# A change to a kernel

A Trainium2 kernel in raw Bass. Each change is traced through the code before it is run; then its result is given, and at the end why.

## The inputs

From the reference program:

~~~python
kernel_name = 'mk_xattn_ffn_d2_seqx_r4_d69b72'
~~~

The reference program's inputs, by name, type and shape:

~~~text
x: float32 [2, 512, 1024]
ctx_4096: float32 [2, 1024, 1024]
mask_SxS2_bk0: bool [512, 1024]
L0_xattn_w_q: float32 [1024, 1024]
L0_xattn_w_k: float32 [256, 1024]
L0_xattn_w_v: float32 [256, 1024]
L0_xattn_w_out: float32 [1024, 1024]
L0_ffn_W_base: float32 [1024, 1024]
L0_ffn_b_base: float32 [1024]
L0_ffn_enc0: float32 [32, 1024]
L0_ffn_enc1: float32 [8, 1024]
L0_ffn_coefs0: float32 [3, 1024, 32]
L0_ffn_coefs1: float32 [3, 1024, 8]
L0_ffn_mask0: bool [3, 1024, 32]
L0_ffn_mask1: bool [3, 1024, 8]
L1_xattn_x1_scale: float32 [1]
L1_xattn_x1_zp: float32 [1]
L1_xattn_x2_scale: float32 [1]
L1_xattn_x2_zp: float32 [1]
L1_ffn_W_res: float32 [16, 1024]
L1_ffn_W_pre: float32 [4, 1024]
L1_ffn_W_post: float32 [4, 1024]
L1_ffn_H_res_base: float32 [4, 4]
L1_ffn_H_pre_base: float32 [4]
L1_ffn_H_post_base: float32 [4]
L1_ffn_gate: float32 [1]
L1_ffn_W_branch: float32 [256, 256]
~~~

## The kernel

This version passes the check below. Parts that the changes do not touch are left out, as marked.

~~~python
from contextlib import ExitStack
import numpy as np
import concourse.bass as bass
import concourse.mybir as mybir
F32 = mybir.dt.float32
F32R = mybir.dt.float32r
BF16 = mybir.dt.bfloat16
U8 = mybir.dt.uint8
ALU = mybir.AluOpType
ACT = mybir.ActivationFunctionType
AX = mybir.AxisListType
ds = bass.ds
P = 128
B, S, D = 2, 512, 1024
# ... lines 15 to 17 left out
KT = D // P
HEADS, GROUPS, DH = 32, 8, 32
HPG = HEADS // GROUPS
BG = B * GROUPS
KVT = GROUPS * DH // P
QT = S // P
NK = S2 // P
HALF = 512
# ... lines 26 to 42 left out
class Handover:
    def __init__(self, nc, right, stack):
        self.XS = right.enter_context(nc.sbuf_tensor("XS", [P, NT, D], F32, side="right"))
        self.XTh = right.enter_context(nc.sbuf_tensor("XTh", [P, KT, TOK], F32R, side="right"))
        self.Qs = self.XTh[:, 0:4, :].rearrange("p (u a) (b q) -> p u (a b) q", u=2, q=S)
        self.Ks = self.XTh[:, 4:6, :]
        self.Vs = self.XTh[:, 6, 0:2 * NK * DH].bitcast(F32).rearrange("p (u k d) -> p u k d", u=2, k=NK)
        self.mk8 = self.XS[:, NT - 1, :].bitcast(U8).rearrange("p (t k) -> p t k", t=QT)
        self.stored = [stack.enter_context(nc.semaphore(f"h_st{u}")) for u in range(2)]
        self.v_stored = stack.enter_context(nc.semaphore("h_vst"))
        self.q2_stored = [stack.enter_context(nc.semaphore(f"h_q2s{u}")) for u in range(2)]
        self.qkv_in = [stack.enter_context(nc.semaphore(f"h_qkv{u}")) for u in range(2)]
        self.mask_in = stack.enter_context(nc.semaphore("h_mask"))
# ... lines 56 to 65 left out
def stage_a(nc, ident, hand, x, ctx_in, ctxT, mask, w_q, w_k, w_v, quant, QHd, QLd, KHd, KLd, Vd, Q2d):
    with ExitStack() as stack:
        def sb(name, shape, dt=F32):
            return stack.enter_context(nc.sbuf_tensor(name, shape, dt))
        def sem(name):
            return stack.enter_context(nc.semaphore(name))
# ... lines 72 to 92 left out
        psM = stack.enter_context(nc.psum_tensor("a_psM", [P, 4, HALF], F32))
        setup = sem("a_setup")
# ... lines 95 to 116 left out
        stored, v_stored, q2_stored = hand.stored, hand.v_stored, hand.q2_stored
# ... lines 118 to 140 left out
        def _(sp):
# ... lines 142 to 162 left out
            def store(m):
                sp.wait_ge(mm_free, m + 1 + 4)
                src, r = weights(m // 2)
                if src is w_q:
                    row = slice(r * P + m % 2 * (GROUPS * P), r * P + m % 2 * (GROUPS * P) + P)
                    hi_dst, lo_dst = (d.rearrange("a r q -> (a r) q")[row, :] for d in (QHd, QLd))
                else:
                    b = int(m >= M_K1)
                    rows = slice(b * GROUPS * DH + r * P, b * GROUPS * DH + (r + 1) * P)
                    cols = slice(m % 2 * HALF, (m % 2 + 1) * HALF)
                    hi_dst, lo_dst = KHd[rows, cols], KLd[rows, cols]
                sp.dma_start(hi_dst, oh[:, m % 2, :].bitcast(F32)).then_inc(stored[m % 2], 16)
                sp.dma_start(lo_dst, ol[:, m % 2, :].bitcast(F32)).then_inc(stored[m % 2], 16)
# ... lines 176 to 196 left out
            sp.dma_start(hand.mk8, mask.rearrange("(t p) k -> p t k", p=P)).then_inc(hand.mask_in, 16)
# ... lines 198 to 213 left out
            for u in range(2):
                sp.wait_ge(stored[u], 32 * (KVT + KT))
# ... lines 216 to 235 left out
        def _(pe):
# ... lines 237 to 283 left out
            pe.wait_ge(setup, 3)
# ... lines 285 to 304 left out
        def _(act):
# ... lines 306 to 323 left out
            def store_hi(m):
                i = store_index(m)
                act.wait_ge(mm_done, m + 1)
                if i >= 2:
                    act.wait_ge(stored[m % 2], 32 * (i // 2))
# ... lines 329 to 335 left out
            act.wait_ge(setup, 3)
# ... lines 337 to 369 left out
        def _(dve):
# ... lines 371 to 391 left out
            def norm_scales(t):
                c = slice(t, t + 1)
                dve.wait_ge(std_ready, t + 1)
                dve.reciprocal(rstd[:, c], sd[:, c]).then_inc(inverse, 1)
                dve.wait_ge(inverse, t + 1)
                dve.scalar_tensor_tensor(out=nmr[:, c], in0=mv[:, t, 0:1], scalar=-1.0, in1=rstd[:, c],
                                         op0=ALU.mult, op1=ALU.mult).then_inc(scales_ready, 1)
# ... lines 399 to 404 left out
            def keep_product(m):
                b = int(m >= M_V1)
                dve.wait_ge(mm_done, m + 1)
                dve.tensor_copy(vT[b][:, m % 2 * HALF:(m % 2 + 1) * HALF], psM[:, m % 4, :]).then_inc(mm_free, 1)
            def keep_values(i):
# ... lines 410 to 413 left out
                dve.tensor_copy(vst[:, gs, :, :].rearrange("p g k d -> p k g d"),
                                psT[:, i % 2, :, :].rearrange("p k (g d) -> p k g d", g=HPG)).then_inc(v_kept, 1)
# ... lines 416 to 459 left out
            dve.reciprocal(qinv[:], qs[:, 0:1]).then_inc(par_ready, 1)
# ... lines 461 to 489 left out
        def _(pool):
            identity(pool, ident, setup)
            pool.memset(eps[:], LN_EPS).then_inc(setup, 1)
            pool.dma_start(qs[:, 0:1], quant[2].partition_broadcast(P)).then_inc(par, 16)
            pool.dma_start(qs[:, 1:2], quant[3].partition_broadcast(P)).then_inc(par, 16)
            for t in range(NT):
# ... lines 496 to 498 left out
                pool.tensor_scalar(xn[:, t % 2, :], XS[:, t, :], rstd[:, t:t + 1], nmr[:, t:t + 1],
                                   ALU.mult, ALU.add).then_inc(xn_ready, 1)
            pool.wait_ge(par_ready, 1)
            for c in range(2 * NK):
                pool.wait_ge(q_in[c % 2], 16 * (c // 2 + 1))
# ... lines 504 to 510 stand in the diff
        def sem(name):
            return stack.enter_context(nc.semaphore(name))
        STEPS = QT * HPG
        BODY = 2 * STEPS
        UNIT = 2 * HPG
        UQ = 2 * P
# ... lines 517 to 535 stand in the diff
        qkv_in = hand.qkv_in
        scored = sem("b_scored")
# ... lines 538 to 550 stand in the diff
            return slice(k // HPG % 2 * P, (k // HPG % 2 + 1) * P)
        @block.sync
        def _(sp):
            def store(bg, u):
                sp.wait_ge(AO_ready, bg + 1)
                sp.dma_start(AOd[ds(bg, 1)].rearrange("a p q -> p (a q)"), AOs[:, u, :]).then_inc(stored[u], 16)
            start_early_loads(sp)
            for u in range(2):
                sp.wait_ge(hand.stored[u], 32 * (KT + B * KVT))
                sp.wait_ge(hand.q2_stored[u], 16 * NK)
            sp.wait_ge(hand.v_stored, 16 * B)
            with sp.Fori(0, BG // 2 - 1) as it:
                for u in range(2):
                    sp.wait_ge(scored, it * BODY + (u + 1) * STEPS)
                    hand.load_scores(sp, QHd, QLd, KHd, KLd, it * 2 + (u + 2), u)
                    sp.wait_ge(weighed, (it * 2 + (u + 1)) * (STEPS // UNIT))
                    hand.load_values(sp, Vd, it * 2 + (u + 2), u)
                    store(it * 2 + u, u)
            sp.wait_ge(stored[0], 16 * (GROUPS // 2))
# ... lines 570 to 579 stand in the diff
                u, j = divmod(k, STEPS)
                qt, h = divmod(j, HPG)
                if j == 0:
                    pe.wait_ge(qkv_in[u], (it + 1) * (16 * QKV_DMAS))
                for n in range(2):
                    last = pe.matmul(psS[:, k % 2, n * HALF:(n + 1) * HALF], Qs[:, u, h, qt * P:(qt + 1) * P],
                                     Ks[:, u, n * HALF:(n + 1) * HALF], start=True, stop=True)
                last.then_inc(scored, 1)
            def weigh(it, k, first=False):
                u, unit, kt = (k // UNIT - 1) // 2 % 2, k // UNIT - 1, k % UNIT
                if kt == 0:
                    pe.wait_ge(kept[0], it * BODY + k)
                    pe.wait_ge(kept[1], it * BODY + k)
                    if unit % 2 == 0 and not first:
                        pe.wait_ge(AO_ready, it * 2 + (u - 1))
                cols = slice(unit % 2 * UQ, (unit % 2 + 1) * UQ)
                for h in range(HPG):
                    last = pe.matmul(psO[h * DH:(h + 1) * DH, u, cols], Vs[:, u, kt, :], PT[:, unit % 2, kt, h, :],
                                     start=(kt == 0), stop=(kt == NK - 1))
                if kt == NK - 1:
                    last.then_inc(weighed, 1)
            def spread_rec(bg, u):
                pe.wait_ge(rec_ready, bg + 1)
                pe.wait_ge(O_kept, bg + 1)
                for qt in range(QT):
                    for h in range(HPG):
                        one = rec[:, u, qt * HPG + h:qt * HPG + h + 1].to_broadcast([P, DH])
                        last = pe.matmul(psO[h * DH:(h + 1) * DH, u, qt * P:(qt + 1) * P], one, ident[:],
                                         start=True, stop=True)
                last.then_inc(spread, 1)
            def body(it, first=False, last=False):
                for k in range(BODY):
                    u, j = divmod(k, STEPS)
# ... lines 613 to 618 left out
                    pe.wait_ge(probs, it * BODY + (k + 1))
                    for f in range(2):
                        if f == 1 and not (first and k < UNIT):
                            weigh(it, k, first)
                        if not (first and k == 0):
                            pe.wait_ge(kept[f], it * BODY + k)
                        for kt in range(NK)[PARTS[f]]:
                            last_t = pe.transpose(psT[:, kt, :], Pr[:, k % PR, kt * P:(kt + 1) * P], ident[:])
                        last_t.then_inc(turned[f], 1)
                        if f == 0 and j == UNIT + 3 and not (first and u == 0):
                            spread_rec(it * 2 + (u - 1), 1 - u)
            score(0, 0)
            score(0, 1)
            body(0, first=True)
# ... lines 633 to 641 stand in the diff
                if first and k == PR - 1:
                    act.wait_ge(mbias_rest, QT - 1)
                act.wait_ge(masked, it * BODY + (k + 1))
                if not (first and k < PR):
                    act.wait_ge(turned[1], it * BODY + (k + 1 - PR))
                u, j = divmod(k, STEPS)
                if j == 0 and not first:
                    act.wait_ge(rec_ready, it * 2 + (u - 1))
                act.activation(Pr[:, k % PR, :], Sc[:, k % 4, :], ACT.Exp, bias=mins[:, k % 4:k % 4 + 1], scale=-1.0,
                               accum_out=sums[:, u, j:j + 1]).then_inc(probs, 1)
            def keep(it, k, first=False):
                act.wait_ge(turned[0], it * BODY + (k + 1))
                if not (first and k < 2 * UNIT):
                    if k % UNIT == 0:
                        act.wait_ge(weighed, it * (BODY // UNIT) + (k // UNIT - 1))
                act.copy(PT[:, (k // UNIT) % 2, PARTS[0], k % HPG, queries(k)], psT[:, PARTS[0], :]).then_inc(kept[0], 1)
            def keep_O(bg, u, first=False):
                act.wait_ge(weighed, (bg + 1) * (STEPS // UNIT))
                if not first:
                    act.wait_ge(AO_ready, bg)
                act.copy(Os[:], psO[:, u, :]).then_inc(O_kept, 1)
            def body(it, first=False, last=False):
                for k in range(BODY):
                    u, j = divmod(k, STEPS)
# ... lines 666 to 670 left out
                    if not (first and u == 0):
                        if j == UNIT:
                            keep_O(it * 2 + (u - 1), 1 - u, first and u == 1)
            exponentials(0, 0, True)
            body(0, first=True)
# ... lines 676 to 682 stand in the diff
                dve.wait_ge(scored, it * BODY + (k + 1))
                if not (first and k < 4):
                    dve.wait_ge(probs, it * BODY + (k - 3))
                qt = (k % STEPS) // HPG
                if first and qt and k == qt * HPG:
                    dve.wait_ge(mbias_rest, qt)
                dve.sem_inc(waited, 1)
                dve.tensor_tensor_reduce(out=Sc[:, k % 4, :], in0=psS[:, k % 2, :], in1=mbias[:, qt, :], scale=1.0,
                                         scalar=3.4e38, op0=ALU.add, op1=ALU.min,
                                         accum_out=mins[:, k % 4:k % 4 + 1]).then_inc(masked, 1)
            def keep(it, k, first=False):
                dve.wait_ge(turned[1], it * BODY + (k + 1))
                if not (first and k < 2 * UNIT):
                    if k % UNIT == 0:
                        dve.wait_ge(weighed, it * (BODY // UNIT) + (k // UNIT - 1))
                dve.tensor_copy(PT[:, (k // UNIT) % 2, PARTS[1], k % HPG, queries(k)], psT[:, PARTS[1], :]
                                ).then_inc(kept[1], 1)
            def reciprocals(bg, u):
                dve.wait_ge(probs, (bg + 1) * STEPS)
                dve.reciprocal(rec[:, u, :], sums[:, u, :]).then_inc(rec_ready, 1)
            def normalise(bg, u, stores):
                dve.wait_ge(spread, bg + 1)
                dve.wait_ge(O_kept, bg + 1)
                if stores is not None:
                    dve.wait_ge(stored[u], stores)
                dve.tensor_tensor(AOs[:, u, :], psO[:, u, :], Os[:], ALU.mult).then_inc(AO_ready, 1)
            def body(it, first=False, last=False):
                for k in range(BODY):
                    u, j = divmod(k, STEPS)
# ... lines 712 to 716 left out
                    if not (first and u == 0):
                        if j == 0:
                            reciprocals(it * 2 + (u - 1), 1 - u)
                        if j == UNIT + 5:
                            normalise(it * 2 + (u - 1), 1 - u, None if first else it * 16)
            dve.sem_inc(stored[1], 16)
            dve.wait_ge(hand.mask_in, 16)
            dve.tensor_scalar(mbias[:, 0, :], mk8[:, 0, :], -MASKED, MASKED, ALU.mult, ALU.add).then_inc(mbias_first, 1)
            dve.wait_ge(mbias_first, 1)
            mask_min(0, 0, True)
            mask_min(0, 1, True)
            body(0, first=True)
# ... lines 729 to 736 stand in the diff
            for qt in range(1, QT):
                pool.tensor_scalar(mbias[:, qt, :], mk8[:, qt, :], -MASKED, MASKED, ALU.mult, ALU.add
                                   ).then_inc(mbias_rest, 1)
class EarlyLoads:
    def __init__(self, nc, stack, XR):
        self.XR = XR
        self.src = stack.enter_context(nc.sbuf_tensor("c_src", [P, 2, D], F32))
        self.wst = stack.enter_context(nc.sbuf_tensor("c_wst", [P, 2, D], F32))
        self.wo_in = [stack.enter_context(nc.semaphore(f"c_wo{h}")) for h in range(2)]
        self.w_in = [stack.enter_context(nc.semaphore(f"c_w{u}")) for u in range(2)]
        self.ao_in = [stack.enter_context(nc.semaphore(f"c_ao{u}")) for u in range(2)]
    def start(self, sp, w_out, W_base):
        for h in range(2):
            ks = slice(h * (KT // 2), (h + 1) * (KT // 2))
            sp.dma_start(self.XR[:, ks, :], w_out[h * (D // 2):(h + 1) * (D // 2), :].rearrange(
                "(k p) n -> p k n", p=P)).then_inc(self.wo_in[h], 16)
        for u in range(2):
            sp.dma_start(self.wst[:, u, :], W_base[u * P:(u + 1) * P, :]).then_inc(self.w_in[u], 16)
    def load_attention(self, sp, AOd, t):
        b, qt = divmod(t, QT)
        sp.dma_start(self.src[:, t % 2, :].rearrange("p (g n) -> p g n", g=GROUPS),
# ... lines 758 to 765 stand in the diff
        self.q2_in = [stack.enter_context(nc.semaphore(f"d_q2in{b}")) for b in range(B)]
    def start(self, sp, quant, Q2d):
        for i in range(4):
            sp.dma_start(self.par[:, i:i + 1], quant[i].partition_broadcast(P)).then_inc(self.par_in, 16)
        for b in range(B):
# ... lines 771 to 789 stand in the diff
        Et = sb("c_Et", [3 * RANK, 2, P], F32R)
        st = sb("c_st", [P, 12])
# ... lines 792 to 799 stand in the diff
        T_step = sem("c_Tstep")
        T_split = sem("c_Tsplit")
        stacks_in = sem("c_stacks")
# ... lines 803 to 806 left out
        wo_in, w_in, ao_in = early.wo_in, early.w_in, early.ao_in
# ... lines 808 to 826 left out
        part, enc = lowr[:, 0, :], lowr[:, 2, :]
        c0 = part[:, 0:EXP * KT * R0].rearrange("p (e n) -> p e n", e=EXP)
        c1 = part[:, EXP * KT * R0:EXP * KT * RANK].rearrange("p (e n) -> p e n", e=EXP)
        m_bytes = lowr[:, 1, 0:2 * P].bitcast(U8)
        m0 = m_bytes[:, 0:EXP * KT * R0].rearrange("p (e n) -> p e n", e=EXP)
        m1 = m_bytes[:, EXP * KT * R0:EXP * KT * RANK].rearrange("p (e n) -> p e n", e=EXP)
        ws = lowr[:, 3, 0:KT * RANK].rearrange("p (t r) -> p t r", t=KT)
# ... lines 834 to 839 stand in the diff
        LAST = NT - 1
        assert sorted([*MID.values(), *END.values()]) == list(range(NT - 1)) and max(END) == LAST - 2
        MID[LAST - 1] = NT - 1
        def row_tile(weights, t):
# ... lines 844 to 849 stand in the diff
                sp.dma_start(c1[:, e, :], coefs1[e].rearrange("(p t) r -> p (t r)", t=KT)).then_inc(low_in, 16)
                sp.dma_start(m0[:, e, :], mask0[e].rearrange("(p t) r -> p (t r)", t=KT)).then_inc(low_in, 16)
# ... lines 852 to 857 stand in the diff
            sp.dma_start(XR[:, 0, :], x[0:P, :]).then_inc(x_in[0], 16)
            sp.dma_start(XR[:, 1:NT, :], x[P:TOK, :].rearrange("(t p) n -> p t n", p=P)).then_inc(x_in[1], 16)
            sp.wait_ge(op_split, 2)
            early.load_attention(sp, AOd, 3)
# ... lines 862 to 866 left out
            def load_base(t):
                if t + 2 < NT:
                    sp.wait_ge(we_split, t + 1)
                    sp.dma_start(wst[:, t % 2, :], W_base[(t + 2) * P:(t + 3) * P, :]).then_inc(w_in[t % 2], 16)
# ... lines 871 to 876 stand in the diff
                if i in MID:
                    load_base(MID[i])
            sp.wait_ge(we_split, NT)
            sp.dma_start(wst[:, 0, :], b_base.partition_broadcast(P)).then_inc(bias_in, 16)
            sp.wait_ge(mm_done, NT + 2)
            late.start(sp, quant, Q2d)
        @block.tensor
        def _(pe):
            def turn(dst_slot, rows, done):
                for k in range(KT):
                    last = pe.transpose(psT[:, dst_slot, k, :], rows[:, k * P:(k + 1) * P], ident[:])
                last.then_inc(done, 1)
            def layer(n, u, w_hi, w_lo, count):
# ... lines 890 to 893 left out
                for k in range(KT):
                    for i, (a, w) in enumerate(((Lh, w_hi), (Lh, w_lo), (Ll, w_hi))):
                        last = pe.matmul(psM[:, u, cols], a[:, u, k, :], w[:, k, cols],
# ... lines 897 to 899 left out
            def first_layer():
                pe.wait_ge(op_split, 1)
                for k in range(KT):
                    pe.wait_ge(wo_split, k + 1)
                    for i, (a, w) in enumerate(((Lh, WOh), (Lh, WOl), (Ll, WOh))):
                        for n in range(2):
# ... lines 906 to 911 stand in the diff
                pe.wait_ge(low, 5)
                for t in range(KT):
                    for n in range(2):
                        cols = slice(n * HALF, (n + 1) * HALF)
                        last = pe.matmul(psT[64 * n:64 * n + RANK, 0].rearrange("p k n -> p (k n)")[:, cols],
                                         ws[:, t, :], fr[:, t, cols], start=(t == 0), stop=(t == KT - 1))
                last.then_inc(T_done, 1)
            def update(t):
                pe.wait_ge(Et_ready, t + 1)
                pe.wait_ge(w_added, t)
                for n in range(2):
                    cols = slice(n * (KT // 2), (n + 1) * (KT // 2))
# ... lines 924 to 929 stand in the diff
                if t in MID:
                    update(MID[t])
# ... lines 932 to 935 left out
                layer(1, t % 2, WOh, WOl, t + 1)
# ... lines 937 to 950 left out
            with pe.Fori(0, NT // 2 - 1) as j:
                ffn_body(j, False)
# ... lines 953 to 959 stand in the diff
                act.activation(Lh[:, t % 2, :, :].rearrange("p k n -> p (k n)"), src[:, t % 2, :], ACT.Copy
                               ).then_inc(op_hi, 1)
# ... lines 962 to 967 left out
            def norm_hi(u, count, mm_count):
                act.wait_ge(xn_turned, count)
                act.wait_ge(mm_done, mm_count)
                act.activation(Lh[:, u, :, :], psT[:, 0, :, :], ACT.Copy).then_inc(op_hi, 1)
# ... lines 972 to 976 left out
                act.activation(row_tile(WEh, t), wst[:, t % 2, :], ACT.Copy).then_inc(we_hi, 1)
            attention_hi(0)
# ... lines 979 to 985 stand in the diff
                if i - 1 in END:
                    weights_hi(END[i - 1])
# ... lines 988 to 1015 left out
        def _(dve):
# ... lines 1017 to 1021 left out
            def coefficients():
                dve.wait_ge(low_in, 16 * LOW_DMAS)
                dve.tensor_tensor(c0, c0, m0, ALU.mult)
                dve.tensor_tensor(c1, c1, m1, ALU.mult).then_inc(low, 1)
# ... lines 1026 to 1038 left out
            def residual(t, u, tiles_before):
# ... lines 1040 to 1043 left out
                dve.tensor_tensor(row, row, psM[:, u, :], ALU.add).then_inc(added, 1)
# ... lines 1045 to 1052 left out
                dve.reciprocal(rstd[:, ds(t, 1)], sd[:]).then_inc(ln, 1)
                dve.wait_ge(ln, t * 3 + (3 * tiles_before + 3))
                dve.scalar_tensor_tensor(out=nmr[:, ds(t, 1)], in0=mv[:, 0:1], scalar=-1.0, in1=rstd[:, ds(t, 1)],
                                         op0=ALU.mult, op1=ALU.mult).then_inc(norm_par, 1)
# ... lines 1057 to 1064 left out
                    encoder_columns(t + 2)
            def weights_lo(t):
                lo_part(row_tile(WEl, t), wst[:, t % 2, :], row_tile(WEh, t), we_hi, t + 1, we_split)
# ... lines 1068 to 1074 stand in the diff
                if i - 1 in END:
                    add_update(END[i - 1])
                residual(i - 1, (i - 1) % 2, 0)
# ... lines 1078 to 1098 left out
                    residual(t, u, NT)
            with dve.Fori(0, NT // 2 - 1) as j:
                ffn_body(j, False)
# ... lines 1102 to 1107 stand in the diff
                row = XR[:, ds(t, 1), :].rearrange("p a n -> p (a n)")
                pool.wait_ge(normed, t + 1)
                pool.tensor_tensor(row, row, wst[:, 0, :], ALU.add).then_inc(biased, 1)
def stage_d(nc, ident, XR, rstd, nmr, late):
    with ExitStack() as stack:
        def sb(name, shape, dt=F32):
            return stack.enter_context(nc.sbuf_tensor(name, shape, dt))
        def sem(name):
            return stack.enter_context(nc.semaphore(name))
        identb = sb("d_identb", [P, P], BF16)
        onesb = sb("d_ones", [P, P], BF16)
        q2, par, q2_in, par_in = late.q2, late.par, late.q2_in, late.par_in
# ... lines 1120 to 1136 left out
        psM = stack.enter_context(nc.psum_tensor("d_psM", [P, 2, D], F32))
        setup = sem("d_setup")
# ... lines 1139 to 1145 left out
        offset = sem("d_offset")
        turned = sem("d_turned")
        kept = sem("d_kept")
# ... lines 1149 to 1157 left out
        def tiles(engine, body, new_batch=None):
# ... lines 1159 to 1169 left out
        def _(pe):
            pe.wait_ge(setup, 2)
# ... lines 1172 to 1176 left out
            def column_sums(b):
                pe.wait_ge(q2_in[b], 16)
                if b:
                    pe.wait_ge(resid, b * QT + 2)
# ... lines 1181 to 1186 left out
                if b == 0:
                    pe.wait_ge(offset, 1)
                    turn(0)
                pe.wait_ge(col_ready, b + 1)
            def body(t, u, b, left):
                if left > 1:
                    pe.wait_ge(offset, t + 2)
                    pe.wait_ge(kept, t + 1)
                    turn(1 - u)
                pe.wait_ge(kept, t + 2)
# ... lines 1197 to 1205 left out
        def _(act):
            act.wait_ge(setup, 1)
# ... lines 1208 to 1214 left out
            def keep(t, u):
                act.wait_ge(turned, t + 1)
                act.wait_ge(mm_done, t + 1)
                act.copy(q1T[:, u, :, :], psB[:, u, :, :]).then_inc(kept, 1)
            def take_off(t, u):
# ... lines 1220 to 1223 left out
                act.activation(q1[:, u, :], y[:, u, :], ACT.Copy, bias=-(ROUND + QMID),
                               accum_out=rowsum[:, u:u + 1]).then_inc(offset, 1)
# ... lines 1226 to 1228 left out
            act.wait_ge(offset, 1)
# ... lines 1230 to 1243 left out
        def _(dve):
            dve.sem_inc(kept, 1)
            dve.sem_inc(mm_done, 2)
            dve.sem_inc(resid, 2)
            dve.tensor_copy(identb[:], ident[:]).then_inc(identb_ready, 1)
            dve.wait_ge(par_in, 64)
            dve.reciprocal(inv1[:], par[:, 0:1]).then_inc(par_step, 1)
            dve.tensor_tensor(s12[:], par[:, 0:1], par[:, 2:3], ALU.mult).then_inc(par_step, 1)
            dve.tensor_scalar(dd[:], par[:, 1:4:2], -1.0, QMID, ALU.mult, ALU.add).then_inc(par_step, 1)
            dve.wait_ge(par_step, 3)
            dve.tensor_scalar(sd12[:], dd[:], s12[:, 0:1], None, ALU.mult).then_inc(par_step, 1)
            dve.wait_ge(par_step, 4)
            dve.tensor_scalar(kdd[:], sd12[:, 0:1], dd[:, 1:2], float(D), ALU.mult, ALU.mult).then_inc(par_step, 1)
# ... lines 1257 to 1267 left out
            def combine(t, u):
# ... lines 1269 to 1281 left out
                dve.reciprocal(rstd[:, ds(t, 1)], sd[:]).then_inc(ln, 1)
                dve.wait_ge(ln, t * 3 + 3)
                dve.scalar_tensor_tensor(out=nmr[:, ds(t, 1)], in0=mv[:, 0:1], scalar=-1.0, in1=rstd[:, ds(t, 1)],
                                         op0=ALU.mult, op1=ALU.mult).then_inc(norm_par, 1)
# ... lines 1286 to 1291 left out
        def _(pool):
            pool.memset(eps[:], LN_EPS).then_inc(setup, 1)
            pool.memset(onesb[:], 1.0).then_inc(setup, 1)
            pool.wait_ge(par_step, 5)
            def body(t, u, b, left):
                row = XR[:, ds(t, 1), :].rearrange("p a n -> p (a n)")
                pool.wait_ge(offset, t + 1)
# ... lines 1299 to 1304 left out
                pool.tensor_tensor(row, row, rowterm[:, u:u + 1].to_broadcast([P, D]), ALU.add).then_inc(corrected, 1)
            tiles(pool, body)
def stage_e(nc, ident, XR, rstd, nmr, W_res, W_pre, W_post, H_res_base, H_pre_base, H_post_base, gate, W_branch, out):
    with ExitStack() as stack:
        def sb(name, shape, dt=F32):
            return stack.enter_context(nc.sbuf_tensor(name, shape, dt))
        def sem(name):
            return stack.enter_context(nc.semaphore(name))
# ... lines 1313 to 1365 left out
        setup = sem("e_setup")
# ... lines 1367 to 1374 left out
        kept = sem("e_kept")
# ... lines 1376 to 1392 left out
        spread = sem("e_spread")
# ... lines 1394 to 1414 left out
        def _(pe):
# ... lines 1416 to 1419 left out
            def turn(t):
                pe.wait_ge(normed, t + 1)
                if t >= 1:
                    pe.wait_ge(kept, t + 1)
# ... lines 1424 to 1426 left out
            def logits(b):
                pe.wait_ge(kept, 2 + (b + 1) * BT)
# ... lines 1429 to 1464 left out
            with pe.Fori(0, NT // 2) as j:
                for u in range(2):
                    t = j * 2 + u
                    pe.wait_ge(spread, t + 1)
# ... lines 1469 to 1476 left out
        def _(act):
# ... lines 1478 to 1486 left out
            act.wait_ge(setup, 2)
# ... lines 1488 to 1504 left out
            def post(t, u):
                act.wait_ge(pre_turned, t + 3)
                act.wait_ge(branch, t + 1)
                act.copy(xpT[:, u, :, :], psP[:, u, :, :]).then_inc(pre_kept, 1)
# ... lines 1509 to 1528 left out
            with act.Fori(0, NT // 2) as j:
                for u in range(2):
# ... lines 1531 to 1537 left out
                    last.then_inc(spread, 1)
        @block.vector
        def _(dve):
# ... lines 1541 to 1549 left out
            dve.memset(wT[:, :, NL:PAD], 0.0).then_inc(kept, 1)
            dve.wait_ge(turned, 1)
            dve.tensor_copy(wT[:, :, 0:NL], psT[:, 1, :, 0:NL]).then_inc(kept, 1)
            def keep(t):
                dve.wait_ge(turned, t + 2)
                dve.tensor_copy(xT[:, :, t * P:(t + 1) * P], psT[:, t % 2, :, :]).then_inc(kept, 1)
# ... lines 1556 to 1566 left out
            def square(t):
                dve.tensor_tensor_reduce(out=junk_dve[:, t % 2, :], in0=XN[:, t, :], in1=XN[:, t, :], scale=1.0, scalar=0.0,
                                         op0=ALU.mult, op1=ALU.add, accum_out=ss[:, t:t + 1]).then_inc(squared_dve, 1)
# ... lines 1570 to 1578 left out
            dve.reciprocal(rr[:], rms[:]).then_inc(rms_step, 1)
# ... lines 1580 to 1582 left out
            dve.reciprocal(gp[:], gp[:]).then_inc(gate_step, 1)
            dve.wait_ge(gate_step, 3)
            dve.tensor_scalar(gt[:], gp[:], -1.0, 1.0, ALU.mult, ALU.add).then_inc(gate_step, 1)
            dve.wait_ge(gate_step, 4)
            dve.wait_ge(setup, 4)
            dve.tensor_scalar(gi[:], gi[:], gt[:, 0:1], None, ALU.mult).then_inc(gate_step, 1)
# ... lines 1589 to 1594 left out
            dve.tensor_tensor(LG[:], LG[:], over(rr[:], NL), ALU.mult).then_inc(lg, 1)
            dve.wait_ge(lg, 1)
            dve.wait_ge(par_in, 80)
            dve.tensor_tensor(LG[:], LG[:], base[:].unsqueeze(1).to_broadcast([P, NT, NL]), ALU.add).then_inc(lg, 1)
# ... lines 1599 to 1604 left out
            dve.tensor_scalar(Zf, LG[:, :, 0:NR], 1.0 / SINK_TAU, None, ALU.mult).then_inc(lg, 1)
# ... lines 1606 to 1609 left out
            dve.reciprocal(hinv[:], hs[:]).then_inc(soft_step, 1)
            dve.wait_ge(soft_step, 2)
            dve.tensor_tensor(hv, hv, over(hinv[:], STREAMS), ALU.mult).then_inc(lg, 1)
# ... lines 1613 to 1626 left out
            dve.reciprocal(ra[:], zx[:]).then_inc(lg, 1)
            dve.wait_ge(lg, 12)
            dve.tensor_scalar(ra[:], ra[:], float(np.exp(-LIFT / 2)), None, ALU.mult).then_inc(lg, 1)
# ... lines 1630 to 1633 left out
            def times(n, axis, factor, out, src):
                for c, g in groups:
                    f = factor[:, g, :].unsqueeze(axis).to_broadcast([P, g.stop - g.start, STREAMS, STREAMS])
                    dve.wait_ge(chain, n + c)
                    dve.tensor_tensor(out[:, g], src[:, g], f, ALU.mult).then_inc(chain, 1)
            def inverse_sum(n, out, how):
# ... lines 1640 to 1642 left out
                for c, g in groups:
                    dve.wait_ge(chain, n + (CHAINS + c))
                    dve.reciprocal(out[:, g, :], zx[:, g, :]).then_inc(chain, 1)
# ... lines 1646 to 1662 left out
            for c, g in groups:
                dve.wait_ge(chain, n + CHAINS + c)
                dve.tensor_scalar(cb[:, g, :], cb[:, g, :], float(np.exp(LIFT)), None, ALU.mult).then_inc(chain, 1)
# ... lines 1666 to 1676 left out
            dve.scalar_tensor_tensor(out=Hv, in0=Tf, scalar=gp[:, 0:1],
                                     in1=gi[:].rearrange("p i j -> p (i j)").unsqueeze(1).to_broadcast([P, NT, NR]),
                                     op0=ALU.mult, op1=ALU.add).then_inc(sink, 1)
            dve.wait_ge(sink, 1)
            def mix(t, before):
# ... lines 1682 to 1684 left out
                for n in range(STREAMS):
                    for i in range(2):
# ... lines 1687 to 1690 left out
                        dve.scalar_tensor_tensor(out=r, in0=xn[:, n * CH:(n + 1) * CH],
                                                 scalar=H[:, ds(t, 1), ij:ij + 1].rearrange("p a n -> p (a n)"),
                                                 in1=r, op0=ALU.mult, op1=ALU.add).then_inc(mixed, 1)
# ... lines 1694 to 1706 left out
        def _(pool):
            pool.memset(eps[:], RMS_EPS).then_inc(setup, 1)
            pool.memset(lift[:], LIFT).then_inc(setup, 1)
            pool.memset(gi[:], 0.0).then_inc(setup, 1)
            pool.wait_ge(setup, 3)
            pool.affine_select(out=gi[:], in_=gi[:], compare_op=ALU.not_equal, fill=1.0, base=0,
                               pattern=[[-1, STREAMS], [1, STREAMS]], channel_multiplier=0).then_inc(setup, 1)
# ... lines 1714 to 1738 left out
def program(nc, x, ctx_in, ctxT, mask, w_q, w_k, w_v, w_out, W_base, b_base, enc0, enc1, coefs0, coefs1, mask0, mask1,
            s1, z1, s2, z2, W_res, W_pre, W_post, H_res_base, H_pre_base, H_post_base, gate, W_branch, fourier, out):
    def scratch(name, shape, dt):
        return nc.dram_tensor(name, shape, dt, kind="Internal").ap()
    QHd, QLd = (scratch(n, [BG, P, S], F32) for n in ("QHd", "QLd"))
    KHd, KLd = (scratch(n, [BG * DH, S2], F32) for n in ("KHd", "KLd"))
    Vd = scratch("Vd", [BG, P, NK * DH], F32)
    Q2d = scratch("Q2d", [B * S2, D], BF16)
    AOd = scratch("AOd", [BG, P, S], F32)
    quant = (s1, z1, s2, z2)
    with nc.sbuf_tensor("ident", [P, P], F32) as ident, ExitStack() as right, ExitStack() as sems:
        hand = Handover(nc, right, sems)
        stage_a(nc, ident, hand, x, ctx_in, ctxT, mask, w_q, w_k, w_v, quant, QHd, QLd, KHd, KLd, Vd, Q2d)
        with nc.sbuf_tensor("XR", [P, NT, D], F32) as XR, nc.sbuf_tensor("rstd", [P, NT], F32) as rstd, \
# ... lines 1753 to 1763 stand in the diff
def kernel(**inputs):
    import concourse.bacc as bacc
    from concourse.bass_utils import run_bass_kernel_spmd
# ... lines 1767 to 1785 left out
    args = [nc.dram_tensor(name, list(a.shape), mybir.dt.from_np(a.dtype), kind="ExternalInput").ap()
# ... lines 1787 to 1791 left out
~~~

## The check

Each version is built for the chip and then run in the instruction-level simulator with its race detector on. The run must end, and the outputs must be finite and agree with the reference within bounds. A version can fail by a data race, a semaphore race, a deadlock, NaN or inf, wrong values, a read of memory that it has not written, or a refusal by the build. The simulator fills memory that was never written with NaN and refuses most reads of bytes that still belong to an earlier tile.

## Change 1, to the kernel above

~~~diff
--- before.py
+++ after.py
@@ -504,7 +504,54 @@
                 pool.wait_ge(q_step, c * 2 + 1)
                 pool.tensor_scalar(qy[:, c % 2, :], cst[:, c % 2, :], qinv[:, 0:1], qs[:, 1:2], ALU.mult, ALU.add
                                    ).then_inc(q_scaled, 1)
-def stage_b(nc, ident, hand, QHd, QLd, KHd, KLd, Vd, AOd, early, start_early_loads):
+class LastUnit:
+    def __init__(self, stack, nc):
+        def sem(name):
+            return stack.enter_context(nc.semaphore(name))
+        self.kept = [sem(f"b_kept{f}") for f in range(2)]
+        self.weighed = sem("b_weighed")
+        self.rec_ready = sem("b_rec")
+        self.spread_done = sem("b_spread")
+        self.O_kept = sem("b_Okept")
+        self.AO_ready = sem("b_AO")
+        self.stored = [sem(f"b_stored{u}") for u in range(2)]
+    def take(self, PT, Vs, rec, sums, Os, AOs, psO):
+        self.PT, self.Vs, self.rec, self.sums, self.Os, self.AOs, self.psO = PT, Vs, rec, sums, Os, AOs, psO
+    def weigh(self, pe):
+        STEPS, UQ = QT * HPG, 2 * P
+        for f in range(2):
+            pe.wait_ge(self.kept[f], BG * STEPS)
+        for kt in range(NK):
+            for h in range(HPG):
+                last = pe.matmul(self.psO[h * DH:(h + 1) * DH, 1, UQ:2 * UQ], self.Vs[:, 1, kt, :],
+                                 self.PT[:, 1, kt, h, :], start=(kt == 0), stop=(kt == NK - 1))
+        last.then_inc(self.weighed, 1)
+    def spread(self, pe, ident):
+        pe.wait_ge(self.rec_ready, BG)
+        pe.wait_ge(self.O_kept, BG)
+        for qt in range(QT):
+            for h in range(HPG):
+                one = self.rec[:, 1, qt * HPG + h:qt * HPG + h + 1].to_broadcast([P, DH])
+                last = pe.matmul(self.psO[h * DH:(h + 1) * DH, 1, qt * P:(qt + 1) * P], one, ident[:],
+                                 start=True, stop=True)
+        last.then_inc(self.spread_done, 1)
+    def keep_O(self, act):
+        act.wait_ge(self.weighed, BG * 2)
+        act.wait_ge(self.AO_ready, BG - 1)
+        act.copy(self.Os[:], self.psO[:, 1, :]).then_inc(self.O_kept, 1)
+    def reciprocals(self, dve):
+        dve.reciprocal(self.rec[:, 1, :], self.sums[:, 1, :]).then_inc(self.rec_ready, 1)
+    def normalise(self, dve):
+        dve.wait_ge(self.spread_done, BG)
+        dve.wait_ge(self.stored[1], 16 * (BG // 2))
+        dve.tensor_tensor(self.AOs[:, 1, :], self.psO[:, 1, :], self.Os[:], ALU.mult).then_inc(self.AO_ready, 1)
+    def store(self, sp, AOd):
+        sp.wait_ge(self.AO_ready, BG)
+        sp.dma_start(AOd[BG - 1], self.AOs[:, 1, :]).then_inc(self.stored[1], 16)
+    def wait_stores(self, engine):
+        engine.wait_ge(self.stored[0], 16 * (BG // 2))
+        engine.wait_ge(self.stored[1], 16 * (BG // 2) + 16)
+def stage_b(nc, ident, hand, QHd, QLd, KHd, KLd, Vd, AOd, early, start_early_loads, end):
     with ExitStack() as stack:
         def sb(name, shape, dt=F32):
             return stack.enter_context(nc.sbuf_tensor(name, shape, dt))
@@ -517,19 +564,20 @@
         assert UNIT == NK
         PR = 4
         PARTS = (slice(0, NK // 2), slice(NK // 2, NK))
+        mins = sb("b_mins", [P, 4])
+        sums = sb("b_sums", [P, 2, STEPS])
+        rec = sb("b_rec", [P, 2, STEPS])
+        Os = sb("b_Os", [P, S])
+        AOs = sb("b_AOs", [P, 2, S])
         mbias = sb("b_mbias", [P, QT, S2], BF16)
         Qs, Ks, Vs, mk8 = hand.Qs, hand.Ks, hand.Vs, hand.mk8
         Sc = hand.XS[:, 0:4, :]
         Pr = hand.XS[:, 4:4 + PR, :]
         PT = sb("b_PT", [P, 2, NK, HPG, UQ])
-        mins = sb("b_mins", [P, 4])
-        sums = sb("b_sums", [P, 2, STEPS])
-        rec = sb("b_rec", [P, 2, STEPS])
-        Os = sb("b_Os", [P, S])
-        AOs = sb("b_AOs", [P, 2, S])
         psS = stack.enter_context(nc.psum_tensor("b_psS", [P, 2, S2], F32))
         psT = stack.enter_context(nc.psum_tensor("b_psT", [P, NK, P], F32))
         psO = stack.enter_context(nc.psum_tensor("b_psO", [P, 2, S], F32))
+        end.take(PT, Vs, rec, sums, Os, AOs, psO)
         mbias_first = sem("b_mbias_first")
         mbias_rest = sem("b_mbias_rest")
         waited = sem("b_waited")
@@ -538,13 +586,8 @@
         masked = sem("b_masked")
         probs = sem("b_probs")
         turned = [sem(f"b_turned{f}") for f in range(2)]
-        kept = [sem(f"b_kept{f}") for f in range(2)]
-        weighed = sem("b_weighed")
-        rec_ready = sem("b_rec")
-        spread = sem("b_spread")
-        O_kept = sem("b_Okept")
-        AO_ready = sem("b_AO")
-        stored = [sem(f"b_stored{u}") for u in range(2)]
+        kept, weighed, rec_ready, spread, O_kept = end.kept, end.weighed, end.rec_ready, end.spread_done, end.O_kept
+        AO_ready, stored = end.AO_ready, end.stored
         block = stack.enter_context(nc.Block())
         QKV_DMAS = 9
         def queries(k):
@@ -570,10 +613,7 @@
             sp.wait_ge(stored[1], 16 * (GROUPS // 2) + 16)
             for t in range(2):
                 early.load_attention(sp, AOd, t)
-            for u in range(2):
-                store(BG - 2 + u, u)
-            sp.wait_ge(stored[0], 16 * (BG // 2))
-            sp.wait_ge(stored[1], 16 * (BG // 2) + 16)
+            store(BG - 2, 0)
         @block.tensor
         def _(pe):
             def score(it, k):
@@ -633,9 +673,6 @@
             with pe.Fori(1, BG // 2 - 1) as it:
                 body(it)
             body(BG // 2 - 1, last=True)
-            for k in range(UNIT):
-                weigh(BG // 2, k)
-            spread_rec(BG - 1, 1)
         @block.scalar
         def _(act):
             def exponentials(it, k, first=False):
@@ -676,7 +713,6 @@
             with act.Fori(1, BG // 2 - 1) as it:
                 body(it)
             body(BG // 2 - 1, last=True)
-            keep_O(BG - 1, 1)
         @block.vector
         def _(dve):
             def mask_min(it, k, first=False):
@@ -729,8 +765,8 @@
             with dve.Fori(1, BG // 2 - 1) as it:
                 body(it)
             body(BG // 2 - 1, last=True)
-            reciprocals(BG - 1, 1)
-            normalise(BG - 1, 1, 16 * (BG // 2))
+            dve.wait_ge(probs, BG * STEPS)
+            end.reciprocals(dve)
         @block.gpsimd
         def _(pool):
             pool.wait_ge(hand.mask_in, 16)
@@ -758,8 +794,8 @@
                      AOd[b * GROUPS:(b + 1) * GROUPS, :, qt * P:(qt + 1) * P].rearrange("g p n -> p g n")
                      ).then_inc(self.ao_in[t % 2], 16)
 class QuantLoads:
-    def __init__(self, nc, stack):
-        self.WOh = stack.enter_context(nc.sbuf_tensor("WOh", [P, KT, D], F32R))
+    def __init__(self, nc, stack, right):
+        self.WOh = right.enter_context(nc.sbuf_tensor("WOh", [P, KT, D], F32R, side="right"))
         self.q2 = self.WOh[:].bitcast(BF16).rearrange("p k (a n) -> p (k a) n", a=2)
         self.par = stack.enter_context(nc.sbuf_tensor("d_par", [P, 4], F32))
         self.par_in = stack.enter_context(nc.semaphore("d_par_in"))
@@ -771,19 +807,21 @@
             rows = Q2d[b * S2:(b + 1) * S2, :].rearrange("(k p) n -> p k n", p=P)
             sp.dma_start(self.q2[:, b * NK:(b + 1) * NK, :], rows).then_inc(self.q2_in[b], 16)
 def stage_c(nc, ident, XR, rstd, nmr, early, late, x, W_base, b_base, AOd, quant, Q2d, enc0, enc1, coefs0, coefs1, mask0,
-            mask1, fourier):
+            mask1, fourier, end):
     with ExitStack() as stack:
         def sb(name, shape, dt=F32):
             return stack.enter_context(nc.sbuf_tensor(name, shape, dt))
         def sem(name):
             return stack.enter_context(nc.semaphore(name))
-        WOh, WOl = late.WOh, sb("WOl", [P, KT, D], F32R)
+        def sb_right(name, shape):
+            return stack.enter_context(nc.sbuf_tensor(name, shape, F32R, side="right"))
+        WOh, WOl = late.WOh, sb_right("WOl", [P, KT, D])
+        Lh, Ll = sb_right("c_Lh", [P, 2, KT, P]), sb_right("c_Ll", [P, 2, KT, P])
         WEh, WEl = sb("WEh", [P, KT, D], F32R), sb("WEl", [P, KT, D], F32R)
-        end = nc.sbuf_base
-        fr = nc.alloc_sbuf_tensor_at("c_fr", [P, KT, D], F32, offset=end - KT * D * 4)
-        lowr = nc.alloc_sbuf_tensor_at("c_lowr", [P, 4, D], F32, offset=end - (KT + 4) * D * 4)
+        top = nc.sbuf_base
+        fr = nc.alloc_sbuf_tensor_at("c_fr", [P, KT, D], F32, offset=top - KT * D * 4)
+        lowr = nc.alloc_sbuf_tensor_at("c_lowr", [P, 4, D], F32, offset=top - (KT + 4) * D * 4)
         src = early.src
-        Lh, Ll = sb("c_Lh", [P, 2, KT, P], F32R), sb("c_Ll", [P, 2, KT, P], F32R)
         wst = early.wst
         TS = sb("c_TS", [3 * RANK, D], F32R)
         ES = sb("c_ES", [3 * RANK, D], F32R)
@@ -792,8 +830,8 @@
         mv = sb("c_mv", [P, 2])
         sd = sb("c_sd", [P, 1])
         eps = sb("c_eps", [P, 1])
+        psM = stack.enter_context(nc.psum_tensor("c_psM", [P, 2, D], F32))
         psT = stack.enter_context(nc.psum_tensor("c_psT", [P, 1, KT, P], F32))
-        psM = stack.enter_context(nc.psum_tensor("c_psM", [P, 2, D], F32))
         setup = sem("c_setup")
         low = sem("c_low")
         T_done = sem("c_Tdone")
@@ -834,6 +872,7 @@
         T32 = part[0:RANK, :]
         hi_rows, lo_rows = WEh[:, 0:2, :], WEh[:, 2:4, :]
         LOW_DMAS = 4 * EXP + 2
+        KEEP_AT, SPREAD_AT, NORMALISE_AT = 2, 1, 4
         T_TILE = 1
         MID = {T_TILE + 2 + i: 2 * i + 1 for i in range(NT // 2 - 1)}
         END = {T_TILE + 1 + i: 2 * i for i in range(NT // 2)}
@@ -844,6 +883,7 @@
             return weights[:, ds(t, 1), :].rearrange("p a n -> p (a n)")
         @block.sync
         def _(sp):
+            sp.wait_ge(end.weighed, BG * 2)
             sp.dma_start(fr[:], fourier.rearrange("(p t) n -> p t n", t=KT)).then_inc(fr_in, 16)
             for e in range(EXP):
                 sp.dma_start(c0[:, e, :], coefs0[e].rearrange("(p t) r -> p (t r)", t=KT)).then_inc(low_in, 16)
@@ -852,6 +892,7 @@
                 sp.dma_start(m1[:, e, :], mask1[e].rearrange("(p t) r -> p (t r)", t=KT)).then_inc(low_in, 16)
             sp.dma_start(enc[0:R0, :], enc0).then_inc(low_in, 16)
             sp.dma_start(enc[R0:RANK, :], enc1).then_inc(low_in, 16)
+            end.store(sp, AOd)
             sp.wait_ge(op_split, 1)
             early.load_attention(sp, AOd, 2)
             sp.wait_ge(wo_split, KT)
@@ -871,6 +912,8 @@
             for i in range(1, NT):
                 if i - 1 in END:
                     load_base(END[i - 1])
+                if i + 3 == QT:
+                    end.wait_stores(sp)
                 if i + 3 < NT:
                     sp.wait_ge(op_split, i + 2)
                     early.load_attention(sp, AOd, i + 3)
@@ -906,6 +949,8 @@
                             cols = slice(n * HALF, (n + 1) * HALF)
                             last = pe.matmul(psM[:, 0, cols], a[:, 0, k, :], w[:, k, cols],
                                              start=(k == 0 and i == 0), stop=(k == KT - 1 and i == 2))
+                    if k == SPREAD_AT:
+                        end.spread(pe, ident)
                 last.then_inc(mm_done, 1)
             def low_product():
                 pe.wait_ge(fr_in, 16)
@@ -924,6 +969,7 @@
                     mm = pe.matmul(psT[:, 0, cols, :].rearrange("p k n -> p (k n)"), Et[:, t % 2, :],
                                    TS[:, n * HALF:(n + 1) * HALF], start=True, stop=True)
                 mm.then_inc(lowrank, 1)
+            end.weigh(pe)
             first_layer()
             for t in range(1, NT):
                 layer(0, t % 2, WOh, WOl, t + 1)
@@ -953,7 +999,6 @@
             ffn_body(NT // 2 - 1, True)
         @block.scalar
         def _(act):
-            act.wait_ge(setup, 1)
             def attention_hi(t):
                 act.wait_ge(ao_in[t % 2], 16 * (t // 2 + 1))
                 act.wait_ge(mm_done, t + 1)
@@ -979,7 +1024,10 @@
             for k in range(KT):
                 act.wait_ge(wo_in[k // (KT // 2)], 16)
                 act.activation(WOh[:, k, :], XR[:, k, :], ACT.Copy).then_inc(wo_hi, 1)
+                if k == KEEP_AT:
+                    end.keep_O(act)
             attention_hi(1)
+            act.wait_ge(setup, 1)
             for i in range(1, NT):
                 if i + 1 < NT:
                     attention_hi(i + 1)
@@ -1068,7 +1116,10 @@
             attention_lo(0)
             for k in range(KT):
                 lo_part(WOl[:, k, :], XR[:, k, :], WOh[:, k, :], wo_hi, k + 1, wo_split)
+                if k == NORMALISE_AT:
+                    end.normalise(dve)
             attention_lo(1)
+            end.wait_stores(dve)
             coefficients()
             dve.wait_ge(x_in[0], 16)
             for i in range(1, NT):
@@ -1102,6 +1153,7 @@
             ffn_body(NT // 2 - 1, True)
         @block.gpsimd
         def _(pool):
+            pool.wait_ge(end.weighed, BG * 2)
             pool.memset(eps[:], LN_EPS).then_inc(setup, 1)
             pool.wait_ge(bias_in, 16)
             with pool.Fori(0, NT) as t:
@@ -1753,11 +1805,12 @@
                 nc.sbuf_tensor("nmr", [P, NT], F32) as nmr:
             with ExitStack() as stack:
                 early = EarlyLoads(nc, stack, XR)
-                stage_b(nc, ident, hand, QHd, QLd, KHd, KLd, Vd, AOd, early, lambda sp: early.start(sp, w_out, W_base))
+                end = LastUnit(sems, nc)
+                stage_b(nc, ident, hand, QHd, QLd, KHd, KLd, Vd, AOd, early, lambda sp: early.start(sp, w_out, W_base), end)
                 right.close()
-                late = QuantLoads(nc, stack)
+                late = QuantLoads(nc, stack, right)
                 stage_c(nc, ident, XR, rstd, nmr, early, late, x, W_base, b_base, AOd, quant, Q2d, enc0, enc1, coefs0,
-                        coefs1, mask0, mask1, fourier)
+                        coefs1, mask0, mask1, fourier, end)
                 stage_d(nc, ident, XR, rstd, nmr, late)
             stage_e(nc, ident, XR, rstd, nmr, W_res, W_pre, W_post, H_res_base, H_pre_base, H_post_base, gate, W_branch,
                     out)
~~~

### Trace

1. Hunks in order.
 - LastUnit: 11 semaphores on `sems`, plus methods for the last unit's tail (bg 15).
 - stage_b: `mins`, `sums`, `rec`, `Os`, `AOs` now precede `mbias` and `PT`; semaphores come from `end`; the tail leaves PE, ACT, DVE and SP.
 - QuantLoads: WOh moves to the right side, in `right`.
 - stage_c: WOl, Lh and Ll go right; `end` becomes `top`; psM precedes psT; the tail is spliced into SP, PE, ACT, DVE and Pool; ACT's `setup` wait moves later.
 - program: builds `end` and passes it on.

2. Counts. BG = 16, QT = 4, HPG = 4, so STEPS = 16, BODY = 32, UNIT = NK = 8. The removed `weigh(8, k)` has unit = -1, u = 1, `unit % 2` = 1, columns 256:512, and waits `kept` at 8*32 = 256. The new one waits `BG * STEPS` = 256 and uses PT[:, 1], Vs[:, 1] and psO[:, 1, 256:512]. One `weighed` increment brings the total to 32, which is `BG * 2`. The removed `keep_O(15, 1)` waited 32 and AO_ready 15, and so does the new one. Same instruction, same counts.

3. Do the bytes read by the tail survive `right.close()` and stage_b's exit? NT = 8 (1024 tokens), so XS is 32 KiB at the right end and XTh is 32 KiB below it. WOh takes XS's place and WOl takes XTh's. Vs is XTh row 6, so WOl[:, 6] lies on it. DVE writes that row only after `wo_hi` 7. ACT runs `end.keep_O(act)` after k = 2, and that waits `weighed` 32, so `wo_hi` 4 and above follow the last read of Vs. WOl rows 0 to 5 lie on Qs and Ks, whose scores ended in stage_b's block. WOh covers Sc, Pr and mk8, also finished there. Ordered.

4. Do Lh and Ll, written before `weighed`, touch PT[:, 1]? Left bytes: ident 512, XR 32768, rstd and nmr 64, src and wst 16384: 49728. Then mins 16, sums 128, rec 128, Os 2048, AOs 4096, mbias 8192: 64336. PT is 65536 and ends at 129872. The right side is 32768 + 32768 + 8192 + 8192 = 81920. The Trainium skill's SBUF page gives about 208 KiB usable, so Ll starts at about 130,900. That is about 1,000 bytes clear; alignment padding of these few tensors is tens of bytes. Narrow but separate.

5. Left side of stage_c, offsets from 49728: WEh from about 0 to 32 KiB, WEl 32 to 64, TS and ES 64 to 72, then Et and the small tensors. PT[:, 1] spans about 46 to 78 KiB. `fr` is WEl's place: its DMA follows `sp.wait_ge(end.weighed, BG * 2)`. `eps` lies in PT[:, 1]: Pool waits the same value. `lowr` is WEh rows 4 to 7, 16 to 32 KiB, over the dead PT[:, 0], and also waits. SP writes TS and ES only after its wait for `end.weighed`, DVE writes Et only after normalise. No early write is found.

6. sums, rec, Os and AOs lie in the first 6.3 KiB, under `hi_rows` and `lo_rows` (WEh rows 0 to 3). Who writes those rows, and after what? On DVE, `end.wait_stores(dve)` precedes `coefficients()`. If ACT writes a high part of T, T needs PE's `low` 5, and the visible `low` increment comes from DVE after wait_stores. ACT's first weights_hi comes at i = 3 (END[2] = 0), after attention_hi(4), whose load SP issues after `end.wait_stores(sp)` at i = 1 (`i + 3 == QT`). Both AOs stores have then landed.

7. DRAM. Loads t = 0 to 3 read AOd[0:8]; stage_b still waits stored[0] 64 and stored[1] 80 ahead of them. Bg 14 and 15 are first read by t = 4, after stored[0] 128 and stored[1] 144. stored[1] begins with DVE's `sem_inc` of 16 and gets eight stores: 144. stored[0] gets eight: 128. Both are reached, and are the final values.

8. Semaphore race on stored[1]? normalise waits 128, which is 16 plus seven stores. The eighth store waits AO_ready 16, which this very normalise raises, so it cannot supply part of the 128. With one store outstanding, the full count means landed data, as the DMA page requires. Store 14 uses stored[0], separately.

9. Deadlock trace. PE weighs with no stage_c input. ACT: attention_hi(0), WOh k = 0, 1, 2, then keep_O once weighed = 32 and AO_ready = 15 (from stage_b's last body). DVE: attention_lo(0), WOl k = 0, 1, 2, then waits `wo_hi` 4. PE needs `wo_split` 2 before k = 1's matmuls, available. Then `spread` waits rec_ready 16 (end of stage_b) and O_kept 16 (ACT). DVE reaches k = 4 and waits spread_done 16. Does PE need `wo_split` 5 before spread? No, SPREAD_AT = 1. DVE normalises, AO_ready = 16, SP stores and proceeds to `op_split`. `wait_stores(dve)` needs only that store. ACT's `setup` wait stands before its i loop; Pool's memset needs only weighed. No cycle.

10. Is the moved `setup` wait too late for a reader? Before it ACT runs only Copy activations and psO's copy; eps is not an operand there. PE's ident was made in stage_a. Closed.

11. PSUM. stage_b: psS banks 0-3, psT 4-5, psO 6-7. stage_c: psM 0-3, psT 4-5, so psO is untouched. The spread goes into bank 7 while psM[:, 0] in banks 0-1 has open groups; the PSUM page limits a clear to the output's own bank and quadrants, so those partial sums stay. In bank 7 PE, ACT (weighed), PE (O_kept), DVE (spread_done) alternate under semaphores. normalise lost its O_kept wait, but spread waits O_kept 16, so Os is ordered transitively.

12. `dve.wait_ge(probs, BG * STEPS)` stands ahead of `end.reciprocals`, so sums is complete. Method and attribute names (`spread`/`spread_done`, `store`/`stored`) do not collide, and `top` avoids shadowing the new `end`. Operands have the same engines and dtypes as the removed ones.

13. Space. stage_c's total is a reshuffle. WOh now lives in `right`, so stage_e runs with 32 KiB still taken, formerly freed by `stack`. stage_e's allocations (lines 1313 to 1365) are left out, so no sum can be formed; this remains a build risk.

14. Weighing. The riskiest new access is PE's read of Vs and PT[:, 1] after their tensors are released; `act.wait_ge(self.weighed, BG * 2)` ahead of `wo_hi` 4, and SP's and Pool's waits on the same value, close it, with Lh and Ll clear by about 1,000 bytes. Counts and ordering agree everywhere printed. What remains is stage_e's unseen space. The forecast is a pass.

Verdict before the run: it passes the check (chance of passing: 75 in 100).

### Result

The version passed the check. It also gave the right result on a Trainium2 chip.

## Why change 1 passed

A near version failed with a data race:

~~~text
RaceCondition: Single-core race (core 0)
READ(b_PT) without proper synchronization with prior op WRITE(c_eps) which is Pool instruction #38, but this READ is only synchronized with Pool instructions through #37.
Prior Instruction I-6563 :  PL Memset out=[dt.float32@c_eps_set:[[1, 128], [1, 1]]] mode=Const constant=925353388  update:S[c_setup]++1
Current Instruction I-5311 :  PE Matmult out=[dt.float32@b_psO_set+66304:[[1024, 32], [1, 256]]] in=[dt.float32@b_PT_set+14848:[[16384, 128], [1, 256]], dt.float32@XTh_set+6592:[[8192, 128], [1, 32]]] start_tensor_calc=False stop_tensor_calc=False tile_size=(128, 32) tile_position=(0, 64) 
~~~

From that version to this one:

~~~diff
--- before.py
+++ after.py
@@ -1000,5 +1000,4 @@
         @block.scalar
         def _(act):
-            act.wait_ge(setup, 1)
             def attention_hi(t):
                 act.wait_ge(ao_in[t % 2], 16 * (t // 2 + 1))
@@ -1029,4 +1028,5 @@
                     end.keep_O(act)
             attention_hi(1)
+            act.wait_ge(setup, 1)
             for i in range(1, NT):
                 if i + 1 < NT:
@@ -1154,4 +1154,5 @@
         @block.gpsimd
         def _(pool):
+            pool.wait_ge(end.weighed, BG * 2)
             pool.memset(eps[:], LN_EPS).then_inc(setup, 1)
             pool.wait_ge(bias_in, 16)
~~~

The riskiest access is the read of `PT[:, 1]` by `end.weigh(pe)`, which now runs in stage_c, after stage_b's tensors are released. stage_c's left-side allocations then reuse those bytes.

The near version's message names the pair: Pool's Memset of `c_eps`, and a PE matmul reading `b_PT_set+14848`. That offset decodes as 8192 + 6*1024 + 2*256, so it is `PT[:, 1, 6, 2, :]`. The other operand, `XTh_set+6592`, is `Vs[:, 1, 6, :]`, and the tile position (0, 64) also gives h = 2. So `eps` lies inside a row that the moved matmuls still read. Nothing held Pool back, because its memset was Pool's first stage_c instruction.

The passing version puts `pool.wait_ge(end.weighed, BG * 2)` before the memset. `weighed` reaches 32 on the last matmul of `end.weigh`. The Trainium skill's TensorE page says matmuls complete in program order, so every read of PT is then over.

Before change 1 the same memset had no such wait, but `weigh(BG // 2, k)` stood inside stage_b's block.

The moved `act.wait_ge(setup, 1)` only lets ACT start `attention_hi(0)` without waiting for Pool. Leaving it in place closes no visible cycle (not run).

The deciding rule, from the message and the code: a write to reused bytes must be ordered after the released tensor's last read.

The trace in hindsight. The forecast was right. Step 5 decided it: `eps` in `PT[:, 1]`, with Pool waiting for 32.

Step 1 is false: "11 semaphores"; `LastUnit` makes 2 + 5 + 2 = 9. Step 9 is false: "`wait_stores(dve)` needs only that store"; it also waits for `stored[0]` at 128, which bg 14's store completes. That store is already issued, so no cycle follows. Step 6 is false in its "under `hi_rows` and `lo_rows`": the first 6.3 KiB lie under WEh rows 0 and 1, which are `hi_rows` alone, and the ordering it gives still covers them.

Step 5's claim about TS, ES and Et, and step 6's about who writes the T rows, rested partly on left-out lines. Step 4's margin of about 1,000 bytes rested on the usable size and unseen padding.

The pass settles step 13's doubt about stage_e's space, and finds no race in the left-out writes on this run.

To carry over. When a stage's last reads are moved past the release of its buffers, place each later allocation on the old bytes. Check that its first writer, even a tiny constant memset on an otherwise idle engine, waits for the last read.
